# A change to a kernel

A Trainium2 kernel in Tile. Each change is traced through the code before it is run; then its result is given, and at the end why.

## The inputs

The reference program's inputs, by name, type and shape:

~~~text
x: float32 [4, 256, 256]
ctx_512: float32 [4, 256, 64]
g_xattn: float32 [2]
g_ffn: float32 [2]
L0_xattn_W_k: float32 [64, 64]
L0_xattn_b_k: float32 [64]
L0_xattn_ln_gamma: float32 [256]
L0_xattn_ln_beta: float32 [256]
L0_ffn_router_w: float32 [8, 256]
L0_ffn_gate_w: float32 [8, 688, 256]
L0_ffn_up_w: float32 [8, 688, 256]
L0_ffn_down_w: float32 [8, 256, 688]
L1_xattn_W: float32 [1, 128]
L1_xattn_b: float32 [1]
L1_ffn_gate_w: float32 [15, 256]
L1_ffn_w1: float32 [15, 176, 256]
L1_ffn_w2: float32 [15, 256, 176]
L1_ffn_w3: float32 [15, 176, 256]
L1_ffn_sw1: float32 [176, 256]
L1_ffn_sw2: float32 [256, 176]
L1_ffn_sw3: float32 [176, 256]
~~~

## The kernel

This version passes the check below. Parts that the changes do not touch are left out, as marked.

~~~python
from contextlib import ExitStack
from itertools import islice
import concourse.bass as bass
import concourse.tile as tile
from concourse import mybir
from concourse.masks import make_identity
from concourse._compat import with_exitstack
F32 = mybir.dt.float32
BF16 = mybir.dt.bfloat16
F16 = mybir.dt.float16
I32 = mybir.dt.int32
U32 = mybir.dt.uint32
AF = mybir.ActivationFunctionType
ALU = mybir.AluOpType
AX = mybir.AxisListType
ENG = mybir.EngineType
P = 128
REM = 48
OFF = 64
CW = OFF + REM
HALF = (P - 1) / 2
ROUND = 1.5 * P * 2**23
TIE = 15 * P
SYNC = mybir.DependencyInfo(mybir.DependencyClass.Sync, mybir.DependencyReason.DATA)
# ... lines 25 to 45 left out
):
    nc = tc.nc
    B, S, H = x.shape
    D = ctxT.shape[0]
    T = B * S
    NT = T // P
    NH = 2
    TH = NT // NH
    HW = TH * P
    NHC = H // P
    NJ = S // P
    P_ASEM = 0.6
    E0, E1 = rw0.shape[2], rw1.shape[2]
    EM = max(E0, E1)
    NSM = max(-(-E * (A + C) // P) for E, (A, C) in ((E0, ROOM0), (E1, ROOM1)))
    const = ctx.enter_context(tc.tile_pool(name="const", bufs=1))
    wpool = ctx.enter_context(tc.tile_pool(name="w", bufs=1))
    rows_in = ctx.enter_context(tc.tile_pool(name="rows", bufs=1))
    small = ctx.enter_context(tc.tile_pool(name="small", bufs=2))
    dram = ctx.enter_context(tc.tile_pool(name="scratch", bufs=1, space=bass.MemoryType.DRAM))
    psum = ctx.enter_context(tc.tile_pool(name="psum", bufs=2, space=bass.MemoryType.PSUM))
    def mm_tile(name):
        return psum.tile([P, 512], F32, tag="mm", name=name, bufs=4)
    def tp_tile(name):
        return psum.tile([P, 512], F32, tag="tp", name=name, bufs=2)
    xs, xb = [], []
    for b in range(B):
        xt = const.tile([P, NJ, H], F32, tag=f"x{b}", name=f"x{b}")
        nc.sync.dma_start(out=xt, in_=x[b].rearrange("(p i) h -> p i h", i=NJ))
        xb.append(xt)
        xs += [xt[:, i, :] for i in range(NJ)]
    def weights(gu, dn, layout, name):
        cols, chunks = gu.shape[-1], dn.shape[2]
        size = {"g": 2 * NHC * cols, "d": chunks * H}
        out = {}
        for region, held in layout:
            wt = wpool.tile([P, sum(size[k] for k, _ in held)], F32, tag=region, name=f"{name}_{region}")
            at = 0
            for k, r in held:
                v = wt[:, at : at + size[k]]
                at += size[k]
                if k == "g":
                    nc.sync.dma_start(out=v, in_=gu[r].rearrange("p s c f -> p (s c f)"))
                    out[k, r] = v.rearrange("p (s c f) -> p s c f", s=2, c=NHC)
                else:
                    nc.sync.dma_start(out=v, in_=dn[r].rearrange("p n h -> p (n h)"))
                    out[k, r] = v.rearrange("p (n h) -> p n h", n=chunks)
        return out, (chunks - 1) // 2
    w0 = weights(gu0, dn0, [(f"{side}{r}", [(side, r)]) for r in range(E0 // 2) for side in "gd"], "w0")
    g_sb = const.tile([P, 4], F32, tag="gates", name="g_sb")
    rw0_sb = const.tile([P, NHC, E0], F32, tag="rw0", name="rw0_sb")
    rw1_sb = const.tile([P, NHC, E1], F32, tag="rw1", name="rw1_sb")
    ident = const.tile([P, P], F32, tag="ident", name="ident")
    make_identity(nc, ident)
    eps_x = const.tile([P, 1], F32, tag="eps_x", name="eps_x")
    nc.vector.memset(eps_x, 1e-5)
    rev = const.tile([P, EM], F32, tag="rev", name="rev")
    nc.gpsimd.iota(rev, pattern=[[-1, EM]], base=EM, channel_multiplier=0, allow_small_or_imprecise_dtypes=True)
    ones = const.tile([P, P], BF16, tag="ones", name="ones")
    nc.gpsimd.memset(ones, 1.0)
    before = const.tile([P, P], BF16, tag="before", name="before")
    nc.gpsimd.affine_select(
        out=before, in_=ones, pattern=[[1, P]], compare_op=ALU.is_gt, fill=0.0, base=0, channel_multiplier=-1
    )
    iota = const.tile([P, P], F16, tag="iota", name="iota")
    nc.gpsimd.iota(iota, pattern=[[1, P]], base=0, channel_multiplier=0, allow_small_or_imprecise_dtypes=True)
    thr = const.tile([P, NSM], F32, tag="thr", name="thr")
    nc.gpsimd.iota(thr, pattern=[[P, NSM]], base=0, channel_multiplier=0, allow_small_or_imprecise_dtypes=True)
    nth = const.tile([P, 2, NT], F32, tag="nth", name="nth")
# ... lines 115 to 122 left out
    for E, (A, C) in ((E0, ROOM0), (E1, ROOM1)):
        first = const.tile([P, E], F32, tag=f"first{E}", name=f"first{E}")
        nc.gpsimd.iota(first, pattern=[[A, E]], base=0, channel_multiplier=0, allow_small_or_imprecise_dtypes=True)
        extra = const.tile([P, E], F32, tag=f"extra{E}", name=f"extra{E}")
        nc.gpsimd.iota(
            extra, pattern=[[C - A, E]], base=E * A - A, channel_multiplier=0, allow_small_or_imprecise_dtypes=True
        )
        nc.gpsimd.tensor_scalar(first, first, HALF, None, ALU.subtract)
        places.append((first, extra))
    sigs = []
    xns = [dram.tile([T, H], F32, name=f"xn{n}") for n in range(2)]
    ys = [dram.tile([2 * T, H], F32, name=f"y{n}") for n in range(2)]
    tg = const.tile([P, 4], F32, tag="tg", name="tg")
    tg_x0, tg_x1, tg_f0, tg_f1 = (tg[:, n : n + 1] for n in range(4))
    c_sig = const.tile([P, 1], F32, tag="c_sig", name="c_sig")
    c_adj = const.tile([P, 1], F32, tag="c_adj", name="c_adj")
    def pair(q):
        return slice(2 * q, 2 * q + 2)
    def attend(xn, xnT, rw_sb, E, held):
        cT = held.tile([D + 1, T], F32, tag="cT", name="cT")
        nc.gpsimd.memset(cT[D : D + 1, :], 1.0)
        wk_sb = held.tile([D + 1, D], F32, tag="wk", name="wk_sb")
        nc.scalar.dma_start(out=g_sb, in_=gates.partition_broadcast(P))
        nc.scalar.dma_start(out=wk_sb, in_=wk)
        for h in range(2):
            nc.scalar.dma_start(out=cT[0:D, bass.ts(h, T // 2)], in_=ctxT[:, bass.ts(h, T // 2)])
        stack = ExitStack()
        work = stack.enter_context(tc.tile_pool(name="attn", bufs=2))
        gam = work.tile([P, S], F32, tag="gam", name="gam", bufs=1)
        nc.scalar.dma_start(out=gam, in_=gamma.partition_broadcast(P))
        bet = work.tile([P, S], F32, tag="bet", name="bet", bufs=1)
        nc.scalar.dma_start(out=bet, in_=beta.partition_broadcast(P))
        nc.scalar.dma_start(out=rw0_sb, in_=rw0)
        wij_sb = held.tile([D, 2], F32, tag="wij", name="wij_sb")
        nc.scalar.dma_start(out=wij_sb, in_=w_ij)
        bij_sb = held.tile([P, 1], F32, tag="bij", name="bij_sb")
        nc.scalar.dma_start(out=bij_sb, in_=b_ij.partition_broadcast(P))
        nc.scalar.dma_start(out=rw1_sb, in_=rw1)
        nc.scalar.activation(tg, g_sb, AF.Tanh)
        nc.scalar.preload_act_table_set("natural_log_exp_and_others")
        nc.gpsimd.tensor_scalar(gam, gam, -1.0, None, ALU.mult)
        nc.gpsimd.tensor_scalar(bet, bet, -1.0, None, ALU.mult)
        mx = work.tile([P, NT, 2], F32, tag="mx", name="mx", bufs=1)
        ex = work.tile([P, NT], F32, tag="ex", name="ex", bufs=1)
        ssq = work.tile([P, NT], F32, tag="ssq", name="ssq", bufs=1)
        rs = work.tile([P, NT], F32, tag="rs", name="rs", bufs=1)
        low = work.tile([P, NT], F32, tag="low", name="low", bufs=1)
        den = work.tile([P, NT], F32, tag="aden", name="aden", bufs=1)
        my = work.tile([P, NT, 2], F32, tag="my", name="my", bufs=1)
        ry = work.tile([P, NT], F32, tag="ry", name="ry", bufs=1)
        by = work.tile([P, NT], F32, tag="by", name="by", bufs=1)
        kvc = work.tile([D, T], F32, tag="kvc", name="kvc", bufs=1)
        lp = psum.tile([P, H], F32, tag="y", name="lp")
        kps, tps, xTs, grams, scores, zs = {}, {}, {}, {}, {}, {}
        def stats(src, to):
            st = small.tile([P, 6], F32, tag="st", name="st", bufs=4)
            n = src.shape[0]
            nc.vector.bn_stats(st[:n], src)
            nc.vector.bn_aggr(to, st[:n])
        def x_stats(b):
            for t in (2 * b, 2 * b + 1):
                stats(xs[t], mx[:, t, :])
            nc.gpsimd.tensor_scalar(
                ex[:, pair(b)], mx[:, pair(b), 1], 1e-6 * S, 1e-6 * S * 1e-5, ALU.mult, ALU.add
            )
        def flip(src, b, to):
            to[b] = tp_tile("tp")
            for k in range(2):
                for c in range(NHC):
                    nc.tensor.transpose(to[b][:, (c * 2 + k) * P : (c * 2 + k + 1) * P], src(k, c), ident)
        def flip_x(b):
            flip(lambda k, c: xs[2 * b + k][:, bass.ts(c, P)], b, tps)
        def lay_x(b):
            xTs[b] = work.tile([P, NHC, 2 * P], F32, tag="xT", name="xT")
            nc.scalar.copy(xTs[b].rearrange("p c t -> p (c t)"), tps.pop(b))
        def keys(h):
            kps[h] = mm_tile("kp")
            nc.tensor.matmul(kps[h][:D, :], lhsT=wk_sb, rhs=cT[:, bass.ts(h, 2 * S)], start=True, stop=True)
        def center(b):
            kp = kps[b // 2][:D, b % 2 * S : (b % 2 + 1) * S]
            mk = small.tile([D, 2], F32, tag="mk", name="mk", bufs=2)
            stats(kp, mk)
            nc.vector.tensor_scalar(kvc[:, bass.ts(b, S)], kp, mk[:, 0:1], None, ALU.subtract)
        def gram(b):
            tps[b, "g"] = tp_tile("gram")
            k = kvc[:, bass.ts(b, S)]
            for c in range(NHC):
                nc.tensor.matmul(
                    tps[b, "g"][:, bass.ts(c, S)], lhsT=k[:, bass.ts(c, P)], rhs=k, start=True, stop=True
                )
        def lay_gram(b):
            grams[b] = work.tile([P, NHC, S], F32, tag="gram", name="gram")
            nc.scalar.copy(grams[b].rearrange("p c t -> p (c t)"), tps.pop((b, "g")))
        def score(b):
            for k in range(2):
                s = mm_tile("score")[:, :S]
                scores[2 * b + k] = s
                for c in range(NHC):
                    nc.tensor.matmul(
                        s, lhsT=xTs[b][:, c, bass.ts(k, P)], rhs=grams[b][:, c, :], start=(c == 0), stop=(c == NHC - 1)
                    )
        def square(b):
            for t in (2 * b, 2 * b + 1):
                junk = work.tile([P, S], BF16, tag="junk", name="junk", bufs=1)
                nc.scalar.activation(
                    junk, scores[t], AF.Square, scale=float(S) ** -0.5, accum_out=ssq[:, t : t + 1]
                )
        def root(b, v, to):
            y = small.tile([P, 2], F32, tag="nr_y", name="nr_y", bufs=3)
            nc.scalar.activation(y, v, AF.Ln)
            nc.scalar.activation(y, y, AF.Exp, scale=-0.5)
            q = small.tile([P, 2], F32, tag="nr_q", name="nr_q", bufs=3)
            nc.gpsimd.tensor_tensor(q, y, y, ALU.mult)
            nc.gpsimd.tensor_tensor(q, q, v, ALU.mult)
            nc.gpsimd.tensor_scalar(q, q, -0.5, 1.5, ALU.mult, ALU.add)
            nc.gpsimd.tensor_tensor(to[:, pair(b)], y, q, ALU.mult)
        def scale_s(b):
            v = small.tile([P, 2], F32, tag="nr_v", name="nr_v", bufs=3)
            nc.gpsimd.tensor_tensor(v, ssq[:, pair(b)], ex[:, pair(b)], ALU.add)
            root(b, v, rs)
        def scaled(b):
            for t in (2 * b, 2 * b + 1):
                zs[t] = work.tile([P, S], F32, tag="z", name="z", bufs=4)
                nc.vector.scalar_tensor_tensor(zs[t], scores.pop(t), rs[:, t : t + 1], gam, ALU.mult, ALU.mult)
                nc.vector.tensor_tensor_reduce(
                    zs[t], zs[t], bet, 1.0, 3e38, ALU.add, ALU.min, low[:, t : t + 1]
                )
        def expo(b):
            for t in (2 * b, 2 * b + 1):
                nc.scalar.activation(
                    zs[t], zs[t], AF.Exp, bias=low[:, t : t + 1], scale=-1.0, accum_out=den[:, t : t + 1]
                )
        def attended(b):
            rd = small.tile([P, 2], F32, tag="rd", name="rd", bufs=2)
            nc.vector.reciprocal(rd, den[:, pair(b)])
            nc.vector.tensor_scalar(rd, rd, tg_x0, None, ALU.mult)
            for k, t in enumerate((2 * b, 2 * b + 1)):
                nc.vector.scalar_tensor_tensor(xs[t], zs.pop(t), rd[:, k : k + 1], xs[t], ALU.mult, ALU.add)
        def y_stats(b):
            for t in (2 * b, 2 * b + 1):
                stats(xs[t], my[:, t, :])
        def scale_y(b):
            v = small.tile([P, 2], F32, tag="nr_v", name="nr_v", bufs=3)
            nc.gpsimd.tensor_scalar(v, my[:, pair(b), 1], 1e-5, None, ALU.add)
            root(b, v, ry)
            nc.gpsimd.tensor_tensor(by[:, pair(b)], my[:, pair(b), 0], ry[:, pair(b)], ALU.mult)
            nc.gpsimd.tensor_scalar(by[:, pair(b)], by[:, pair(b)], -1.0, None, ALU.mult)
        def normal(b):
            for t in (2 * b, 2 * b + 1):
                if t == NT - 1:
                    nc.vector.tensor_scalar(
                        xn[:, t, :], xs[t], ry[:, t : t + 1], by[:, t : t + 1], ALU.mult, ALU.add
                    )
                else:
                    nc.scalar.activation(
                        xn[:, t, :], xs[t], AF.Identity, bias=by[:, t : t + 1], scale=ry[:, t : t + 1]
                    )
                keep(0, xn, t)
        def flip_y(b):
            flip(lambda k, c: xn[:, 2 * b + k, bass.ts(c, P)], b, tps)
        def lay_y(b):
            tv = tps.pop(b).rearrange("p (c t) -> p c t", c=NHC)
            dst = xnT[:, :, b * 2 * P : (b + 1) * 2 * P]
            if b == B - 1:
                nc.scalar.copy(dst[:, 0], tv[:, 0])
                nc.vector.tensor_copy(dst[:, 1], tv[:, 1])
            else:
                nc.vector.tensor_copy(dst, tv)
        def choose(b):
            logits_of(b, lp, xnT, rw_sb, E)
        for f, a in (
            (flip_x, 0), (lay_x, 0), (x_stats, 0), (keys, 0), (flip_x, 1), (lay_x, 1), (center, 0), (center, 1),
            (keys, 1), (x_stats, 1), (gram, 0), (lay_gram, 0), (gram, 1), (lay_gram, 1), (center, 2), (center, 3),
            (score, 0), (square, 0), (scale_s, 0), (x_stats, 2), (score, 1), (square, 1), (scale_s, 1),
            (x_stats, 3), (flip_x, 2), (lay_x, 2), (gram, 2), (lay_gram, 2),
            (scaled, 0), (expo, 0), (score, 2), (scaled, 1), (square, 2), (scale_s, 2),
            (flip_x, 3), (expo, 1), (lay_x, 3), (gram, 3), (lay_gram, 3),
            (attended, 0), (y_stats, 0), (score, 3), (scaled, 2), (square, 3), (scale_s, 3), (scale_y, 0), (normal, 0),
            (expo, 2), (attended, 1), (y_stats, 1), (flip_y, 0), (lay_y, 0), (choose, 0),
            (scaled, 3), (scale_y, 1), (normal, 1), (expo, 3), (attended, 2), (y_stats, 2),
            (flip_y, 1), (lay_y, 1), (choose, 1), (scale_y, 2), (normal, 2),
            (attended, 3), (y_stats, 3), (scale_y, 3), (flip_y, 2), (lay_y, 2), (normal, 3), (flip_y, 3),
            (choose, 2), (lay_y, 3), (choose, 3),
        ):
            f(a)
        stack.close()
        si_p = {}
        def own_scores():
            nc.vector.tensor_scalar(c_sig, tg_x1, P_ASEM, None, ALU.mult)
            nc.vector.tensor_scalar(c_adj, tg_x1, 1.0 - P_ASEM, None, ALU.mult)
            si_p[0] = mm_tile("si_p")
            for t in range(NT):
                nc.tensor.matmul(
                    si_p[0][:, t : t + 1],
                    lhsT=cT[0:D, t // NJ * S + t % NJ : (t // NJ + 1) * S : NJ],
                    rhs=wij_sb[:, 0:1],
                    start=True,
                    stop=True,
                )
        def sigmoids():
            si = held.tile([P, NT], F32, tag="si", name="si")
            nc.vector.tensor_scalar(si, si_p[0][:, :NT], bij_sb, None, ALU.add)
            wj_bc = held.tile([D, P], F32, tag="wj_bc", name="wj_bc")
            nc.vector.tensor_copy(wj_bc, wij_sb[:, 1:2].to_broadcast([D, P]))
            for h in range(2):
                sj = mm_tile("sj")
                nc.tensor.matmul(sj, lhsT=wj_bc, rhs=cT[0:D, bass.ts(h, 2 * S)], start=True, stop=True)
                for k in range(2 * NJ):
                    t = h * 2 * NJ + k
                    sg = const.tile([P, S], F32, tag=f"sig{t}", name=f"sig{t}")
# ... lines 333 to 335 left out
    def bc(v, E):
        return v.unsqueeze(2).to_broadcast([P, NT, E])
    def first_max(v, E, oh, work):
        m = small.tile([P, NT], F32, tag="m", name="m", bufs=2)
        nc.vector.tensor_reduce(m, v, AX.X, ALU.max)
        nc.vector.tensor_tensor(oh, v, bc(m, E), ALU.is_equal)
        sc = work.tile([P, NT, E], F32, tag="sc", name="sc")
        nc.vector.tensor_tensor(
            sc, oh, rev[:, :E].unsqueeze(1).to_broadcast([P, NT, E]), ALU.mult
        )
        ms = work.tile([P, NT], F32, tag="ms", name="ms")
        nc.vector.tensor_reduce(ms, sc, AX.X, ALU.max)
        nc.vector.tensor_tensor(oh, sc, bc(ms, E), ALU.is_equal)
        return m
    def top2(lg, E, oh, work):
        m1 = first_max(lg, E, oh[:, 0], work)
        rest = work.tile([P, NT, E], F32, tag="rest", name="rest")
        nc.vector.scalar_tensor_tensor(rest, oh[:, 0], -1e30, lg, ALU.mult, ALU.add)
        return m1, first_max(rest, E, oh[:, 1], work)
    def top2_distinct(lp, E, oh, both, work):
        m1 = small.tile([P, NT], F32, tag="m1", name="m1", bufs=2)
        nc.vector.tensor_reduce(m1, lp, AX.X, ALU.max)
        nc.vector.tensor_tensor(oh[:, 0], lp, bc(m1, E), ALU.is_equal)
        rest = work.tile([P, NT, E], F32, tag="rest", name="rest")
        nc.vector.scalar_tensor_tensor(rest, oh[:, 0], -1e30, lp, ALU.mult, ALU.add)
        m2 = small.tile([P, NT], F32, tag="m2", name="m2", bufs=2)
        nc.vector.tensor_reduce(m2, rest, AX.X, ALU.max)
        nc.vector.tensor_tensor(both, lp, bc(m2, E), ALU.is_ge)
        return m1, m2, lambda: nc.vector.tensor_tensor(oh[:, 1], rest, bc(m2, E), ALU.is_equal)
    def weigh0(lg, m1, m2, pk, work):
        d = work.tile([P, NT], F32, tag="d0", name="d0")
        e2 = work.tile([P, NT], F32, tag="e2", name="e2")
        den = work.tile([P, NT], F32, tag="den0", name="den0")
        def exps():
            nc.vector.tensor_tensor(d, m2, m1, ALU.subtract)
            nc.scalar.activation(e2, d, AF.Exp)
        def shares():
            nc.vector.tensor_scalar(den, e2, 1.0, None, ALU.add)
            nc.vector.reciprocal(den, den)
            nc.vector.tensor_scalar(pk[:, 0, :], den, tg_f0, None, ALU.mult)
            nc.vector.tensor_tensor(pk[:, 1, :], e2, pk[:, 0, :], ALU.mult)
        return [exps, shares]
    def weigh1(lg, m1, m2, pk, work):
        E = E1
        d = work.tile([P, NT], F32, tag="d1", name="d1")
        pr = work.tile([P, NT, E], F32, tag="pr", name="pr")
        e2 = work.tile([P, NT], F32, tag="e21", name="e21")
        den = work.tile([P, NT], F32, tag="den1", name="den1")
        def exps():
            nc.vector.tensor_tensor(lg, lg, bc(m1, E), ALU.subtract)
            nc.vector.tensor_tensor(d, m2, m1, ALU.subtract)
            nc.scalar.activation(pr, lg, AF.Exp)
            nc.scalar.activation(e2, d, AF.Exp)
        def shares():
            nc.vector.tensor_reduce(den, pr, AX.X, ALU.add)
            nc.vector.reciprocal(den, den)
            nc.vector.tensor_scalar(pk[:, 0, :], den, tg_f1, None, ALU.mult)
            nc.vector.tensor_tensor(pk[:, 1, :], e2, pk[:, 0, :], ALU.mult)
        return [exps, shares]
    def dispatch(lp, oh, n, E, A, C, NS, idx_in, idx_out, most, work, fill):
        both = work.tile([P, NT + 1, E], BF16, tag="both", name="both")
# ... lines 397 to 413 left out
        excess = work.tile([1, 2], F32, tag="excess", name="excess")
        odd = work.tile([1, E], F32, tag="odd", name="odd")
# ... lines 416 to 421 left out
        row = work.tile([P, NT, E], F32, tag="row", name="row")
        nc.vector.tensor_tensor(row, rank, first, ALU.add)
        far = work.tile([P, NT, E], F32, tag="far", name="far")
        nc.vector.scalar_tensor_tensor(far, rank, float(A), extra, ALU.is_ge, ALU.mult)
        nc.vector.tensor_tensor(row, row, far, ALU.add)
        own = work.tile([P, 2, NT, E], F32, tag="own", name="own")
        nc.vector.tensor_tensor(own, oh, row.unsqueeze(1).to_broadcast([P, 2, NT, E]), ALU.mult)
        dest = work.tile([P, 2 * NT], F32, tag="dest", name="dest")
        nc.vector.tensor_reduce(dest, own.rearrange("p k t e -> p (k t) e"), AX.X, ALU.add)
        sf = work.tile([P, 2 * NT], F32, tag="sf", name="sf")
        nc.vector.tensor_scalar(sf, dest, ROUND, ROUND, ALU.add, ALU.subtract)
        jf = work.tile([P, 2 * NT], F32, tag="jf", name="jf")
        nc.vector.scalar_tensor_tensor(jf, dest, HALF, sf, ALU.add, ALU.subtract)
        mark = work.tile([P, 2 * NT, NS], F16, tag="mark", name="mark")
# ... lines 436 to 445 left out
        for m in range(2 * NT):
            am = work.tile([P, P], F16, tag="am", name="am", bufs=6)
# ... lines 448 to 454 left out
    def gate_up_steps(x, w, e, nf, a, work):
# ... lines 456 to 458 left out
        def sl_tile():
            return work.tile([P, n], F32, tag=f"sl{n}", name="sl")
        def whole(f):
            col = CW + (j * nf + f) * P
            ps = []
            for side in range(2):
                pt = mm_tile("gu")[:, :n]
                for c in range(NHC):
                    nc.tensor.matmul(
                        pt, lhsT=g[:, side, c, col : col + P], rhs=x[:, c, :], start=(c == 0), stop=(c == NHC - 1)
                    )
                ps.append(pt)
            kept[f] = sl_tile(), ps[1]
            nc.scalar.activation(kept[f][0], ps[0], AF.Silu)
        def whole_product(f):
            sl, up = kept.pop(f)
            nc.vector.tensor_tensor(a[:, f, :], sl, up, ALU.mult)
# ... lines 476 to 490 left out
        def rest_product():
            sl, pt = kept.pop(nf)
            r = slice(j * OFF, j * OFF + REM)
            nc.vector.tensor_tensor(a[r, nf, :], sl[:REM], pt[OFF : OFF + REM, :n], ALU.mult)
        steps = [(lambda f=f: whole(f), lambda f=f: whole_product(f)) for f in range(nf)]
        return steps + [(rest, rest_product)]
    def gate_up(x, w, e, nf, a, work, between=lambda: None):
        for mm, product in gate_up_steps(x, w, e, nf, a, work):
            mm()
            product()
            between()
    def down(y, parts, w, nf):
        whole = len(parts) == 1
        at = 0
        places_in_y = []
        for _, _, cols in parts:
# ... lines 507 to 520 left out
    def y_tile():
        return psum.tile([P, H], F32, tag="y", name="y")
    def sorted_picks(n, w, nf, E, A, C, NS, idx_in, idx_out, meanwhile):
        G = P // C
        scatters = []
        straight = G == 2
        with tc.tile_pool(name=f"slots{n}", bufs=2, reuse_waits="tile") as work:
            acts = [work.tile([P, nf + 1, A + C], F32, tag=f"a{k}", name=f"a{k}", bufs=1) for k in range(4 if straight else 2)]
            tails = None
            if not straight:
                tails = work.tile([P, nf + 1, P], F32, tag="tails", name="tails", bufs=1)
            def gathered(s):
                xg = rows_in.tile([P, H], F32, tag="xg", name="xg", bufs=5)
                nc.gpsimd.indirect_dma_start(
                    out=xg,
                    out_offset=None,
                    in_=xns[n],
                    in_offset=bass.IndirectOffsetOnAxis(ap=idx_in[:, s : s + 1].bitcast(U32), axis=0),
                )
                return xg
            def turned(xg):
                tp = tp_tile("tpx")
                for c in range(NHC):
                    nc.tensor.transpose(tp[:, bass.ts(c, P)], xg[:, bass.ts(c, P)], ident)
                return tp[:, : NHC * P].rearrange("p (c t) -> p c t", c=NHC)
            def returned(s, y, rows):
                yo = work.tile([P, H], F32, tag="yo", name="yo", bufs=5 if straight else 3)
# ... lines 548 to 559 left out
            def fetch(e):
                if e % G == 0:
                    rows_of[e, "tail"] = gathered(E * A // P + e // G)
                for b in range(A // P):
                    rows_of[e, b] = gathered(e * A // P + b)
            def load_steps(e):
                def shared_slot():
                    tp = turned(rows_of.pop((e, "tail")))
                    for q in range(min(G, E - e)):
                        xe[e + q] = work.tile([P, NHC, A + C], F32, tag="xe", name="xe", bufs=G + 2)
                        nc.vector.tensor_copy(xe[e + q][:, :, A:], tp[:, :, q * C : (q + 1) * C])
                def own_slot(b):
                    nc.vector.tensor_copy(xe[e][:, :, b * P : (b + 1) * P], turned(rows_of.pop((e, b))))
                steps = [shared_slot] if e % G == 0 else []
                return steps + [lambda b=b: own_slot(b) for b in range(A // P)]
# ... lines 575 to 628 left out
    def all_rows(n, w, nf, E, oh):
        with tc.tile_pool(name=f"dense{n}", bufs=2) as work:
            xn = work.tile([P, NT, H], F32, tag="xn", name="xn_d", bufs=1)
            nc.gpsimd.dma_start(out=xn, in_=xns[n].rearrange("(p t) h -> p t h", t=NT))
            acc = work.tile([P, NT, 2, H], F32, tag="acc", name="acc", bufs=1)
            nc.vector.memset(acc, 0.0)
            acts = [work.tile([P, nf + 1, 256], F32, tag=f"a{k}", name="a_d", bufs=1) for k in range(2)]
            for a in acts:
                nc.vector.memset(a[:, nf, :], 0.0)
            for h in range(T // 256):
                xnT = work.tile([P, NHC, 256], F32, tag="xnT", name="xnT_d", bufs=1)
# ... lines 640 to 658 left out
    def returns(n, scatters, work, bufs):
        tiles = []
        yv = ys[n].rearrange("(p t k) h -> t p k h", t=NT, k=2)
        for t in range(NT):
            yt = work.tile([P, 2, H], F32, tag="yt", name="yt", bufs=bufs)
            ld = (nc.sync, nc.scalar)[t % 2].dma_start(out=yt, in_=yv[t])
            for sc in scatters:
                tc.add_manual_dep(ld.ins, sc.ins.name, SYNC, reason="its rows may come from any slot")
            tiles.append(yt)
        return tiles
    def logits_of(q, lp, xnT, rw_sb, E):
        for t in (2 * q, 2 * q + 1):
            for c in range(NHC):
                nc.tensor.matmul(
                    lp[:, t * E : (t + 1) * E],
                    lhsT=xnT[:, c, bass.ts(t, P)],
                    rhs=rw_sb[:, c, :],
                    start=(c == 0),
                    stop=(c == NHC - 1),
                )
    def keep(n, xn, t):
        nc.sync.dma_start(out=xns[n].rearrange("(p t) h -> t p h", t=NT)[t], in_=xn[:, t, :])
    def diagonals(pk, dg):
        def one(t, k):
            nc.scalar.activation(dg[:, k, t, :], ident, AF.Copy, scale=pk[:, k, t : t + 1])
        return [lambda t=t, k=k: one(t, k) for t in range(NT) for k in range(2)]
    def mix(scatters, dg, xn, xnT, rw_sb, E, work, mw):
        yts = returns(0, scatters, mw, NT)
        mv = work.tile([P, NT, 2], F32, tag="mv_x", name="mv_x")
        sd = work.tile([P, NT], F32, tag="sd_x", name="sd_x")
        r = work.tile([P, NT], F32, tag="r_x", name="r_x")
        s = work.tile([P, NT], F32, tag="s_x", name="s_x")
        mz = work.tile([P, NT, 2], F32, tag="mv_z", name="mv_z")
        sz = work.tile([P, NT], F32, tag="sd_z", name="sd_z")
        rz = work.tile([P, NT], F32, tag="r_z", name="r_z")
        bz = work.tile([P, NT], F32, tag="b_z", name="b_z")
        lp = psum.tile([P, H], F32, tag="y", name="lp")
        sums, turned = {}, {}
        def add(t):
            sums[t] = mm_tile("sum")[:, :H]
            for k, (lhsT, rhs) in enumerate(
                ((ident, xs[t]), (dg[:, 0, t, :], yts[t][:, 0, :]), (dg[:, 1, t, :], yts[t][:, 1, :]))
            ):
                nc.tensor.matmul(sums[t], lhsT=lhsT, rhs=rhs, start=(k == 0), stop=(k == 2))
        def stats(src, to, t):
            st = work.tile([P, 6], F32, tag="st", name="st_m", bufs=4)
            nc.vector.bn_stats(st, src)
            nc.vector.bn_aggr(to[:, t, :], st)
        def dev_x(q):
            nc.scalar.activation(sd[:, pair(q)], mv[:, pair(q), 1], AF.Sqrt, bias=eps_x)
        def scale_x(q):
            nc.vector.reciprocal(r[:, pair(q)], sd[:, pair(q)])
            nc.vector.tensor_scalar(s[:, pair(q)], r[:, pair(q)], c_adj, 1.0, ALU.mult, ALU.add)
        def mixed(t):
            nc.vector.scalar_tensor_tensor(xs[t], sums[t], s[:, t : t + 1], sigs[t], ALU.mult, ALU.add)
        def dev_z(q):
            nc.scalar.activation(sz[:, pair(q)], mz[:, pair(q), 1], AF.Sqrt, bias=eps_x)
        def scale_z(q):
            nc.vector.reciprocal(rz[:, pair(q)], sz[:, pair(q)])
            nc.vector.scalar_tensor_tensor(
                bz[:, pair(q)], mz[:, pair(q), 0], -1.0, rz[:, pair(q)], ALU.mult, ALU.mult
            )
        def normal(t):
            if t == NT - 1:
                nc.vector.tensor_scalar(
                    xn[:, t, :], xs[t], mz[:, t, 0:1], rz[:, t : t + 1], ALU.subtract, ALU.mult
                )
            else:
                nc.scalar.activation(
                    xn[:, t, :], xs[t], AF.Identity, bias=bz[:, t : t + 1], scale=rz[:, t : t + 1]
                )
            keep(1, xn, t)
        def turn(q):
            turned[q] = tp_tile("tpm")
            for k in range(2):
                for c in range(NHC):
                    nc.tensor.transpose(
                        turned[q][:, (c * 2 + k) * P : (c * 2 + k + 1) * P], xn[:, 2 * q + k, bass.ts(c, P)], ident
                    )
        def lay(q):
            tv = turned.pop(q).rearrange("p (c t) -> p c t", c=NHC)
            dst = xnT[:, :, q * 2 * P : (q + 1) * 2 * P]
            if q == NT // 2 - 1:
                nc.scalar.copy(dst[:, 0], tv[:, 0])
                nc.vector.tensor_copy(dst[:, 1], tv[:, 1])
            elif q == NT // 2 - 2:
                nc.vector.tensor_copy(dst, tv)
            else:
                nc.scalar.copy(dst, tv)
        def choose(q):
            logits_of(q, lp, xnT, rw_sb, E)
        def sx(t):
            stats(sums[t], mv, t)
        def sz_(t):
            stats(xs[t], mz, t)
        for f, a in (
            (add, 0), (add, 1), (add, 2), (add, 3),
            (sx, 0), (sx, 1), (dev_x, 0), (sx, 2), (scale_x, 0), (mixed, 0), (mixed, 1), (add, 4), (add, 5),
            (sx, 3), (dev_x, 1), (sz_, 0), (sz_, 1), (dev_z, 0), (scale_x, 1), (mixed, 2), (mixed, 3),
            (add, 6), (add, 7), (scale_z, 0), (normal, 0), (normal, 1),
            (sx, 4), (sx, 5), (dev_x, 2), (sz_, 2), (sz_, 3), (dev_z, 1), (turn, 0), (lay, 0), (choose, 0),
            (scale_x, 2), (mixed, 4), (mixed, 5), (scale_z, 1), (normal, 2), (normal, 3),
            (sx, 6), (sx, 7), (dev_x, 3), (sz_, 4), (sz_, 5), (dev_z, 2), (turn, 1), (lay, 1), (choose, 1),
            (scale_x, 3), (mixed, 6), (mixed, 7), (scale_z, 2), (normal, 4), (normal, 5),
            (sz_, 6), (sz_, 7), (dev_z, 3), (turn, 2), (scale_z, 3), (normal, 6), (normal, 7), (lay, 2),
# ... lines 764 to 766 left out
        def last_term():
            b = work.tile([P, NT], F32, tag="b_x", name="b_x")
            nc.vector.scalar_tensor_tensor(b, mv[:, :, 0], -1.0, r, ALU.mult, ALU.mult)
            nc.vector.tensor_scalar(b, b, c_adj, None, ALU.mult)
            for t in range(NT):
                nc.scalar.activation(xs[t], xs[t], AF.Identity, bias=b[:, t : t + 1])
        return lp, last_term, [[], [], []]
    def experts(n, w, E, room, rw_sb, weigh, before_it, shared=None):
        w, nf = w
        A, C = room
        NS = -(-E * (A + C) // P)
        pk = small.tile([P, 2, NT], F32, tag="pk", name=f"pk{n}", bufs=1)
        oh = small.tile([P, 2, NT, E], F32, tag=f"oh{n}", name=f"oh{n}", bufs=1)
        idx_in = small.tile([P, NSM], I32, tag="idx_in", name="idx_in", bufs=1)
        idx_out = small.tile([P, NSM], I32, tag="idx_out", name="idx_out", bufs=1)
        most = small.tile([1, 1], I32, tag="most", name="most", bufs=1)
        lg = small.tile([P, NT, E], F32, tag=f"lg{n}", name=f"lg{n}", bufs=1)
        with (
            tc.tile_pool(name=f"norm{n}", bufs=1) as norm,
            tc.manual_schedule(engines={ENG.PE, ENG.Activation, ENG.DVE}),
        ):
            xn = norm.tile([P, NT, H], F32, tag="xn", name="xn_f")
            xnT = norm.tile([P, NHC, T], F32, tag="xnT", name="xnT_f")
            lp, later, fills = before_it(xn, xnT, rw_sb, E, norm)
            with (
                tc.tile_pool(name=f"route{n}", bufs=1, reuse_waits="tile") as work,
                tc.tile_pool(name=f"shared{n}", bufs=2, reuse_waits="tile") as sh,
            ):
                if shared is not None:
                    acts = [sh.tile([P, nf + 1, HW], F32, tag="a", name="a_s") for _ in range(NH)]
                    for a in acts:
                        nc.gpsimd.memset(a[:, nf, :], 0.0)
                    steps = [
                        gate_up_steps(xnT[:, :, h * HW : (h + 1) * HW], w, shared, nf, acts[h], sh)
                        for h in range(NH)
                    ]
                    (g0, r0), (g1, r1) = steps
                    fills = [[g0[0]], [r0[0], g0[1], g1[0]], [r1[0], r0[1], g1[1], r1[1]]]
                def fill(k):
                    for step in fills[k]:
                        step()
# ... lines 808 to 814 left out
                if shared is not None:
                    for t in range(NT):
                        h, k = divmod(t, TH)
                        y = y_tile()
                        down(y, [(shared, acts[h], slice(k * P, (k + 1) * P))], w, nf)
                        nc.vector.scalar_tensor_tensor(xs[t], y, tg_f1, xs[t], ALU.mult, ALU.add)
        dg = None
        if n == 0:
            dg = const.tile([P, 2, NT, P], F32, tag="dg", name="dg")
        with tc.tile_pool(name=f"weigh{n}", bufs=1, reuse_waits="tile") as work:
            behind = []
            if n == 0:
                behind = diagonals(pk, dg) + [
                    lambda sg=sg: nc.vector.tensor_scalar(sg, sg, c_sig, None, ALU.mult) for sg in sigs
                ]
            held = nc.values_load(
                most[0:1, 0:1], min_val=0, max_val=2**26, skip_runtime_bounds_check_because="a count of tokens"
            )
            with tc.If(held <= A + C) as fits, tc.manual_schedule(engines={ENG.PE, ENG.Activation, ENG.DVE}):
                aside = weigh(lg, m1, m2, pk, work) + behind
                scatters = sorted_picks(n, w, nf, E, A, C, NS, idx_in, idx_out, aside)
# ... lines 836 to 841 left out
    scatters, _, dg = experts(0, w0, E0, ROOM0, rw0_sb, weigh0, attend)
# ... lines 843 to 854 left out
    def mixed_norm(xn, xnT, rw_sb, E, work):
        with tc.tile_pool(name="mix", bufs=1) as mw:
            return mix(scatters, dg, xn, xnT, rw_sb, E, work, mw)
    scatters1, pk, _ = experts(1, w1, E1, ROOM1, rw1_sb, weigh1, mixed_norm, E1)
    with tc.tile_pool(name="back", bufs=1) as work:
# ... lines 860 to 870 left out
def _pack(gate, up, down):
    import numpy as np
    E, F, H = gate.shape
# ... lines 874 to 878 left out
        for side, w in enumerate((gate, up)):
# ... lines 880 to 888 left out
def kernel(**inputs):
# ... lines 890 to 893 left out
    D = v["ctx_512"].shape[-1]
    H = v["x"].shape[-1]
    def rows(w):
        return w.T.reshape(H // P, P, -1).transpose(1, 0, 2)
    gu0, dn0 = _pack(v["L0_ffn_gate_w"], v["L0_ffn_up_w"], v["L0_ffn_down_w"])
# ... lines 899 to 921 left out
    for name, a in given.items():
        a = np.ascontiguousarray(a)
        arrays[f"in_{name}_dram"] = a
        args.append(
            nc.dram_tensor(
# ... lines 927 to 929 left out
    args.append(nc.dram_tensor("out_dram", v["x"].shape, F32, kind="ExternalOutput").ap())
# ... lines 931 to 935 left out
~~~

## The check

Each version is built for the chip and then run in the instruction-level simulator with its race detector on. The run must end, and the outputs must be finite and agree with the reference within bounds. A version can fail by a data race, a semaphore race, a deadlock, NaN or inf, wrong values, a read of memory that it has not written, or a refusal by the build. The simulator fills memory that was never written with NaN and refuses most reads of bytes that still belong to an earlier tile. Tile gives a tile its slot at its first write; tiles of one tag take their slots in the order in which the code first writes them, while other ready work may be reordered; a deadlock over slots is found when the kernel is built.

## Change 1, to the kernel above

~~~diff
--- before.py
+++ after.py
@@ -68,12 +68,16 @@
         return psum.tile([P, 512], F32, tag="mm", name=name, bufs=4)
     def tp_tile(name):
         return psum.tile([P, 512], F32, tag="tp", name=name, bufs=2)
+    early = ExitStack()
+    cT = early.enter_context(tc.tile_pool(name="ctx", bufs=1)).tile([D + 1, T], F32, tag="cT", name="cT")
     xs, xb = [], []
     for b in range(B):
         xt = const.tile([P, NJ, H], F32, tag=f"x{b}", name=f"x{b}")
         nc.sync.dma_start(out=xt, in_=x[b].rearrange("(p i) h -> p i h", i=NJ))
         xb.append(xt)
         xs += [xt[:, i, :] for i in range(NJ)]
+        if b < 2:
+            nc.sync.dma_start(out=cT[0:D, bass.ts(b, T // 2)], in_=ctxT[:, bass.ts(b, T // 2)])
     def weights(gu, dn, layout, name):
         cols, chunks = gu.shape[-1], dn.shape[2]
         size = {"g": 2 * NHC * cols, "d": chunks * H}
@@ -91,7 +95,9 @@
                     nc.sync.dma_start(out=v, in_=dn[r].rearrange("p n h -> p (n h)"))
                     out[k, r] = v.rearrange("p (n h) -> p n h", n=chunks)
         return out, (chunks - 1) // 2
-    w0 = weights(gu0, dn0, [(f"{side}{r}", [(side, r)]) for r in range(E0 // 2) for side in "gd"], "w0")
+    def weights0(pairs):
+        return weights(gu0, dn0, [(f"{side}{r}", [(side, r)]) for r in pairs for side in "gd"], "w0")
+    w0 = weights0(range(E0 // 2 - 1))
     g_sb = const.tile([P, 4], F32, tag="gates", name="g_sb")
     rw0_sb = const.tile([P, NHC, E0], F32, tag="rw0", name="rw0_sb")
     rw1_sb = const.tile([P, NHC, E1], F32, tag="rw1", name="rw1_sb")
@@ -136,16 +142,14 @@
     tg_x0, tg_x1, tg_f0, tg_f1 = (tg[:, n : n + 1] for n in range(4))
     c_sig = const.tile([P, 1], F32, tag="c_sig", name="c_sig")
     c_adj = const.tile([P, 1], F32, tag="c_adj", name="c_adj")
+    ry = const.tile([P, NT], F32, tag="ry", name="ry")
     def pair(q):
         return slice(2 * q, 2 * q + 2)
     def attend(xn, xnT, rw_sb, E, held):
-        cT = held.tile([D + 1, T], F32, tag="cT", name="cT")
         nc.gpsimd.memset(cT[D : D + 1, :], 1.0)
         wk_sb = held.tile([D + 1, D], F32, tag="wk", name="wk_sb")
+        nc.scalar.dma_start(out=wk_sb, in_=wk)
         nc.scalar.dma_start(out=g_sb, in_=gates.partition_broadcast(P))
-        nc.scalar.dma_start(out=wk_sb, in_=wk)
-        for h in range(2):
-            nc.scalar.dma_start(out=cT[0:D, bass.ts(h, T // 2)], in_=ctxT[:, bass.ts(h, T // 2)])
         stack = ExitStack()
         work = stack.enter_context(tc.tile_pool(name="attn", bufs=2))
         gam = work.tile([P, S], F32, tag="gam", name="gam", bufs=1)
@@ -154,14 +158,17 @@
         nc.scalar.dma_start(out=bet, in_=beta.partition_broadcast(P))
         nc.scalar.dma_start(out=rw0_sb, in_=rw0)
         wij_sb = held.tile([D, 2], F32, tag="wij", name="wij_sb")
-        nc.scalar.dma_start(out=wij_sb, in_=w_ij)
+        nc.gpsimd.dma_start(out=wij_sb, in_=w_ij)
         bij_sb = held.tile([P, 1], F32, tag="bij", name="bij_sb")
-        nc.scalar.dma_start(out=bij_sb, in_=b_ij.partition_broadcast(P))
-        nc.scalar.dma_start(out=rw1_sb, in_=rw1)
+        nc.gpsimd.dma_start(out=bij_sb, in_=b_ij.partition_broadcast(P))
+        nc.gpsimd.dma_start(out=rw1_sb, in_=rw1)
         nc.scalar.activation(tg, g_sb, AF.Tanh)
         nc.scalar.preload_act_table_set("natural_log_exp_and_others")
         nc.gpsimd.tensor_scalar(gam, gam, -1.0, None, ALU.mult)
         nc.gpsimd.tensor_scalar(bet, bet, -1.0, None, ALU.mult)
+        part = work.tile([P, P], F32, tag="part", name="part", bufs=1)
+        nc.gpsimd.memset(part, 1.0 / H)
+        rwc = held.tile([P, NHC, E], F32, tag="rwc", name="rwc")
         mx = work.tile([P, NT, 2], F32, tag="mx", name="mx", bufs=1)
         ex = work.tile([P, NT], F32, tag="ex", name="ex", bufs=1)
         ssq = work.tile([P, NT], F32, tag="ssq", name="ssq", bufs=1)
@@ -169,11 +176,10 @@
         low = work.tile([P, NT], F32, tag="low", name="low", bufs=1)
         den = work.tile([P, NT], F32, tag="aden", name="aden", bufs=1)
         my = work.tile([P, NT, 2], F32, tag="my", name="my", bufs=1)
-        ry = work.tile([P, NT], F32, tag="ry", name="ry", bufs=1)
         by = work.tile([P, NT], F32, tag="by", name="by", bufs=1)
         kvc = work.tile([D, T], F32, tag="kvc", name="kvc", bufs=1)
         lp = psum.tile([P, H], F32, tag="y", name="lp")
-        kps, tps, xTs, grams, scores, zs = {}, {}, {}, {}, {}, {}
+        kps, tps, xTs, yTs, gps, grams, scores, vs, ys_, zs = ({} for _ in range(10))
         def stats(src, to):
             st = small.tile([P, 6], F32, tag="st", name="st", bufs=4)
             n = src.shape[0]
@@ -195,6 +201,13 @@
         def lay_x(b):
             xTs[b] = work.tile([P, NHC, 2 * P], F32, tag="xT", name="xT")
             nc.scalar.copy(xTs[b].rearrange("p c t -> p (c t)"), tps.pop(b))
+        def router():
+            mp = tp_tile("mp")
+            for c in range(NHC):
+                nc.tensor.matmul(mp[:, :E], lhsT=part, rhs=rw_sb[:, c, :], start=(c == 0), stop=(c == NHC - 1))
+            nc.vector.tensor_tensor(
+                rwc, rw_sb, mp[:, :E].unsqueeze(1).to_broadcast([P, NHC, E]), ALU.subtract
+            )
         def keys(h):
             kps[h] = mm_tile("kp")
             nc.tensor.matmul(kps[h][:D, :], lhsT=wk_sb, rhs=cT[:, bass.ts(h, 2 * S)], start=True, stop=True)
@@ -204,18 +217,17 @@
             stats(kp, mk)
             nc.vector.tensor_scalar(kvc[:, bass.ts(b, S)], kp, mk[:, 0:1], None, ALU.subtract)
         def gram(b):
-            tps[b, "g"] = tp_tile("gram")
+            gps[b] = mm_tile("gram")
             k = kvc[:, bass.ts(b, S)]
             for c in range(NHC):
-                nc.tensor.matmul(
-                    tps[b, "g"][:, bass.ts(c, S)], lhsT=k[:, bass.ts(c, P)], rhs=k, start=True, stop=True
-                )
+                nc.tensor.matmul(gps[b][:, bass.ts(c, S)], lhsT=k[:, bass.ts(c, P)], rhs=k, start=True, stop=True)
         def lay_gram(b):
             grams[b] = work.tile([P, NHC, S], F32, tag="gram", name="gram")
-            nc.scalar.copy(grams[b].rearrange("p c t -> p (c t)"), tps.pop((b, "g")))
+            nc.scalar.copy(grams[b].rearrange("p c t -> p (c t)"), gps.pop(b))
         def score(b):
+            both = mm_tile("score")
             for k in range(2):
-                s = mm_tile("score")[:, :S]
+                s = both[:, bass.ts(k, S)]
                 scores[2 * b + k] = s
                 for c in range(NHC):
                     nc.tensor.matmul(
@@ -227,19 +239,20 @@
                 nc.scalar.activation(
                     junk, scores[t], AF.Square, scale=float(S) ** -0.5, accum_out=ssq[:, t : t + 1]
                 )
-        def root(b, v, to):
-            y = small.tile([P, 2], F32, tag="nr_y", name="nr_y", bufs=3)
+        def rough_root(v):
+            y = small.tile([P, 2], F32, tag="nr_y", name="nr_y", bufs=4)
             nc.scalar.activation(y, v, AF.Ln)
             nc.scalar.activation(y, y, AF.Exp, scale=-0.5)
-            q = small.tile([P, 2], F32, tag="nr_q", name="nr_q", bufs=3)
-            nc.gpsimd.tensor_tensor(q, y, y, ALU.mult)
-            nc.gpsimd.tensor_tensor(q, q, v, ALU.mult)
-            nc.gpsimd.tensor_scalar(q, q, -0.5, 1.5, ALU.mult, ALU.add)
-            nc.gpsimd.tensor_tensor(to[:, pair(b)], y, q, ALU.mult)
-        def scale_s(b):
-            v = small.tile([P, 2], F32, tag="nr_v", name="nr_v", bufs=3)
-            nc.gpsimd.tensor_tensor(v, ssq[:, pair(b)], ex[:, pair(b)], ALU.add)
-            root(b, v, rs)
+            return y
+        def root_s(b):
+            vs[b] = small.tile([P, 2], F32, tag="nr_v", name="nr_v", bufs=4)
+            nc.vector.tensor_tensor(vs[b], ssq[:, pair(b)], ex[:, pair(b)], ALU.add)
+            ys_[b] = rough_root(vs[b])
+        def newton(b):
+            q = small.tile([P, 2], F32, tag="nr_q", name="nr_q", bufs=2)
+            nc.vector.tensor_tensor(q, ys_[b], ys_[b], ALU.mult)
+            nc.vector.scalar_tensor_tensor(q, q, -0.5, vs[b], ALU.mult, ALU.mult)
+            nc.vector.scalar_tensor_tensor(rs[:, pair(b)], q, 1.5, ys_[b], ALU.add, ALU.mult)
         def scaled(b):
             for t in (2 * b, 2 * b + 1):
                 zs[t] = work.tile([P, S], F32, tag="z", name="z", bufs=4)
@@ -262,49 +275,50 @@
             for t in (2 * b, 2 * b + 1):
                 stats(xs[t], my[:, t, :])
         def scale_y(b):
-            v = small.tile([P, 2], F32, tag="nr_v", name="nr_v", bufs=3)
+            v = small.tile([P, 2], F32, tag="ny_v", name="ny_v", bufs=3)
             nc.gpsimd.tensor_scalar(v, my[:, pair(b), 1], 1e-5, None, ALU.add)
-            root(b, v, ry)
+            y = rough_root(v)
+            q = small.tile([P, 2], F32, tag="ny_q", name="ny_q", bufs=3)
+            nc.gpsimd.tensor_tensor(q, y, y, ALU.mult)
+            nc.gpsimd.tensor_tensor(q, q, v, ALU.mult)
+            nc.gpsimd.tensor_scalar(q, q, -0.5, 1.5, ALU.mult, ALU.add)
+            nc.gpsimd.tensor_tensor(ry[:, pair(b)], y, q, ALU.mult)
             nc.gpsimd.tensor_tensor(by[:, pair(b)], my[:, pair(b), 0], ry[:, pair(b)], ALU.mult)
             nc.gpsimd.tensor_scalar(by[:, pair(b)], by[:, pair(b)], -1.0, None, ALU.mult)
         def normal(b):
             for t in (2 * b, 2 * b + 1):
-                if t == NT - 1:
-                    nc.vector.tensor_scalar(
-                        xn[:, t, :], xs[t], ry[:, t : t + 1], by[:, t : t + 1], ALU.mult, ALU.add
-                    )
-                else:
-                    nc.scalar.activation(
-                        xn[:, t, :], xs[t], AF.Identity, bias=by[:, t : t + 1], scale=ry[:, t : t + 1]
-                    )
+                nc.scalar.activation(
+                    xn[:, t, :], xs[t], AF.Identity, bias=by[:, t : t + 1], scale=ry[:, t : t + 1]
+                )
                 keep(0, xn, t)
         def flip_y(b):
-            flip(lambda k, c: xn[:, 2 * b + k, bass.ts(c, P)], b, tps)
+            flip(lambda k, c: xs[2 * b + k][:, bass.ts(c, P)], b, tps)
         def lay_y(b):
+            yTs[b] = work.tile([P, NHC, 2 * P], F32, tag="yT", name="yT")
             tv = tps.pop(b).rearrange("p (c t) -> p c t", c=NHC)
-            dst = xnT[:, :, b * 2 * P : (b + 1) * 2 * P]
             if b == B - 1:
-                nc.scalar.copy(dst[:, 0], tv[:, 0])
-                nc.vector.tensor_copy(dst[:, 1], tv[:, 1])
+                nc.scalar.copy(yTs[b][:, 0], tv[:, 0])
+                nc.vector.tensor_copy(yTs[b][:, 1], tv[:, 1])
             else:
-                nc.vector.tensor_copy(dst, tv)
+                nc.scalar.copy(yTs[b], tv)
         def choose(b):
-            logits_of(b, lp, xnT, rw_sb, E)
-        for f, a in (
-            (flip_x, 0), (lay_x, 0), (x_stats, 0), (keys, 0), (flip_x, 1), (lay_x, 1), (center, 0), (center, 1),
-            (keys, 1), (x_stats, 1), (gram, 0), (lay_gram, 0), (gram, 1), (lay_gram, 1), (center, 2), (center, 3),
-            (score, 0), (square, 0), (scale_s, 0), (x_stats, 2), (score, 1), (square, 1), (scale_s, 1),
-            (x_stats, 3), (flip_x, 2), (lay_x, 2), (gram, 2), (lay_gram, 2),
-            (scaled, 0), (expo, 0), (score, 2), (scaled, 1), (square, 2), (scale_s, 2),
-            (flip_x, 3), (expo, 1), (lay_x, 3), (gram, 3), (lay_gram, 3),
-            (attended, 0), (y_stats, 0), (score, 3), (scaled, 2), (square, 3), (scale_s, 3), (scale_y, 0), (normal, 0),
-            (expo, 2), (attended, 1), (y_stats, 1), (flip_y, 0), (lay_y, 0), (choose, 0),
-            (scaled, 3), (scale_y, 1), (normal, 1), (expo, 3), (attended, 2), (y_stats, 2),
-            (flip_y, 1), (lay_y, 1), (choose, 1), (scale_y, 2), (normal, 2),
-            (attended, 3), (y_stats, 3), (scale_y, 3), (flip_y, 2), (lay_y, 2), (normal, 3), (flip_y, 3),
-            (choose, 2), (lay_y, 3), (choose, 3),
+            logits_of(b, lp, yTs.pop(b), rwc, E)
+        for f, *a in (
+            (flip_x, 0), (router,), (x_stats, 0), (flip_x, 1), (lay_x, 0), (x_stats, 1), (keys, 0), (lay_x, 1),
+            (x_stats, 2), (keys, 1), (center, 0), (flip_x, 2), (center, 1), (gram, 0), (lay_x, 2),
+            (center, 2), (gram, 1), (lay_gram, 0), (center, 3), (score, 0), (lay_gram, 1), (x_stats, 3),
+            (score, 1), (square, 0), (gram, 2), (root_s, 0), (square, 1), (newton, 0), (flip_x, 3),
+            (scaled, 0), (gram, 3), (lay_gram, 2), (root_s, 1), (score, 2), (lay_gram, 3), (newton, 1),
+            (expo, 0), (scaled, 1), (square, 2), (attended, 0), (lay_x, 3), (root_s, 2), (score, 3),
+            (expo, 1), (newton, 2), (flip_y, 0), (scaled, 2), (square, 3), (lay_y, 0), (attended, 1),
+            (root_s, 3), (choose, 0), (expo, 2), (newton, 3), (y_stats, 0), (flip_y, 1), (scaled, 3),
+            (lay_y, 1), (scale_y, 0), (choose, 1), (attended, 2), (expo, 3), (flip_y, 2), (normal, 0),
+            (attended, 3), (lay_y, 2), (y_stats, 1), (choose, 2), (y_stats, 2), (scale_y, 1), (flip_y, 3),
+            (y_stats, 3), (scale_y, 2), (lay_y, 3), (normal, 1), (choose, 3), (normal, 2), (scale_y, 3),
+            (normal, 3),
         ):
-            f(a)
+            f(*a)
+        w0[0].update(weights0([E0 // 2 - 1])[0])
         stack.close()
         si_p = {}
         def own_scores():
@@ -368,6 +382,7 @@
         den = work.tile([P, NT], F32, tag="den0", name="den0")
         def exps():
             nc.vector.tensor_tensor(d, m2, m1, ALU.subtract)
+            nc.vector.tensor_tensor(d, d, ry, ALU.mult)
             nc.scalar.activation(e2, d, AF.Exp)
         def shares():
             nc.vector.tensor_scalar(den, e2, 1.0, None, ALU.add)
@@ -666,12 +681,13 @@
                 tc.add_manual_dep(ld.ins, sc.ins.name, SYNC, reason="its rows may come from any slot")
             tiles.append(yt)
         return tiles
-    def logits_of(q, lp, xnT, rw_sb, E):
-        for t in (2 * q, 2 * q + 1):
+    def logits_of(q, lp, xT, rw_sb, E):
+        for k in range(2):
+            t = 2 * q + k
             for c in range(NHC):
                 nc.tensor.matmul(
                     lp[:, t * E : (t + 1) * E],
-                    lhsT=xnT[:, c, bass.ts(t, P)],
+                    lhsT=xT[:, c, bass.ts(k, P)],
                     rhs=rw_sb[:, c, :],
                     start=(c == 0),
                     stop=(c == NHC - 1),
@@ -746,7 +762,7 @@
             else:
                 nc.scalar.copy(dst, tv)
         def choose(q):
-            logits_of(q, lp, xnT, rw_sb, E)
+            logits_of(q, lp, xnT[:, :, q * 2 * P : (q + 1) * 2 * P], rw_sb, E)
         def sx(t):
             stats(sums[t], mv, t)
         def sz_(t):
@@ -783,10 +799,10 @@
         lg = small.tile([P, NT, E], F32, tag=f"lg{n}", name=f"lg{n}", bufs=1)
         with (
             tc.tile_pool(name=f"norm{n}", bufs=1) as norm,
-            tc.manual_schedule(engines={ENG.PE, ENG.Activation, ENG.DVE}),
+            tc.manual_schedule(engines={ENG.PE, ENG.Activation, ENG.DVE, ENG.SP}),
         ):
             xn = norm.tile([P, NT, H], F32, tag="xn", name="xn_f")
-            xnT = norm.tile([P, NHC, T], F32, tag="xnT", name="xnT_f")
+            xnT = norm.tile([P, NHC, T], F32, tag="xnT", name="xnT_f") if n else None
             lp, later, fills = before_it(xn, xnT, rw_sb, E, norm)
             with (
                 tc.tile_pool(name=f"route{n}", bufs=1, reuse_waits="tile") as work,
@@ -820,6 +836,7 @@
                         nc.vector.scalar_tensor_tensor(xs[t], y, tg_f1, xs[t], ALU.mult, ALU.add)
         dg = None
         if n == 0:
+            early.close()
             dg = const.tile([P, 2, NT, P], F32, tag="dg", name="dg")
         with tc.tile_pool(name=f"weigh{n}", bufs=1, reuse_waits="tile") as work:
             behind = []
~~~

### Trace

1. The diff, hunk by hunk.
- `cT` moves to a pool `ctx` held by `early`. Its two halves are loaded on SP after `x0` and `x1`.
- `weights0` splits the w0 loads: pairs 0 to E0//2-2 load first, the last pair after the attention list.
- `ry` moves to `const`. `wk` is loaded ahead of `gates` on the scalar queue; `w_ij`, `b_ij` and `rw1` move to gpsimd.
- `part`, `rwc` and `router` are new. `router` uses one `tp` PSUM tile.
- `gram` moves from tag `tp` to `mm`. `score` uses one `mm` tile for both halves.
- `root` becomes `rough_root`, `root_s` and `newton`. `scale_y` gets tags `ny_v` and `ny_q`.
- `normal` is all ACT. `flip_y` reads `xs`, `lay_y` writes `yT`, and `choose` reads `yTs` and `rwc`.
- The list of (function, b) is reordered. `weigh0` multiplies `d` by `ry`. `logits_of` indexes by `k`.
- ENG.SP joins the manual schedule, `xnT` exists only for n=1, and `early.close()` follows the norm pool.

2. Sizes. The list runs b from 0 to 3, so B=4. `NHC * 2 * P` columns of a [P,512] PSUM tile and the use of x as S-wide give NHC=2, S=256, H=256, T=1024 and NT=8.

3. `cT`. Who writes rows 0 to D-1 before `keys(0)`? The two SP DMAs do, with b=0 writing columns 0:512 and b=1 writing 512:1024. Row D comes from `nc.gpsimd.memset(cT[D : D + 1, :], 1.0)`. Closed: both are tracked writes. The pool closes after the norm and route pools, so last in, first out is kept.

4. Router arithmetic. `part` is 1/H on [P,P], and the sum over c gives the column mean of rw on every partition. `rwc` is rw minus that mean, so y·rwc equals (y-mean)·rw. The positive factor 1/std does not change the top two, and `weigh0` restores it through `nc.vector.tensor_tensor(d, d, ry, ALU.mult)`, both [P,NT]. The algebra holds. The VectorE op has one PSUM input, `mp`, which is legal.

5. `mm` slots, bufs=4. First writes: kp0, kp1, gram0, gram1, score0, score1, gram2, gram3, score2, score3. The fifth can take kp0's slot, read last by `center(1)`, which is listed before `(score, 0)`. The sixth can take kp1's or gram0's slot: `(center, 3)` and `(lay_gram, 0)` come before. gram2 can take the one of these that is left. gram3 can take gram1's, gone after `(lay_gram, 1)`. score2 can take score0's, popped by `(scaled, 0)` earlier. score3 can take score1's slot after `(scaled, 1)`, also earlier. No cycle arises here.

6. `tp` slots, bufs=2. flip_x0, mp, flip_x1: the third can use mp's slot after the router subtraction. Even if it took flip_x0's slot, it would wait for `lay_x(0)` on ACT, which waits for nothing of flip_x1. flip_x2 follows lay_x0 and lay_x1. flip_x3 follows lay_x2. flip_y0 follows lay_x3. Each flip_y from 1 to 3 follows the previous lay_y. Clean.

7. `z`, bufs=4. scaled0 and scaled1 fill four slots. scaled2 follows `(attended, 0)`, scaled3 follows `(attended, 1)`. Each attended follows its expo. Fine.

8. `xT`. `lay_x` makes `work.tile([P, NHC, 2 * P], F32, tag="xT", name="xT")` with no `bufs`, so it takes the pool's: `tc.tile_pool(name="attn", bufs=2)`, which the diff leaves alone. There are two slots. First trips: lay_x0 takes one, lay_x1 the other. lay_x2 needs one back. Who reads xT0? Only `score(0)`, through `lhsT=xTs[b][:, c, bass.ts(k, P)]`. Is `(score, 0)` ahead of `(lay_x, 2)`? The new list reads `(gram, 0), (lay_x, 2), (center, 2), (gram, 1), (lay_gram, 0), (center, 3), (score, 0)`. It is not.

9. Could score0 still run on PE while ACT waits in lay_x2? `score(0)` has `rhs=grams[b][:, c, :]`, and grams[0] is written by `nc.scalar.copy(grams[b]..., gps.pop(b))` in `lay_gram(0)`, on ACT. `lay_x` is also `nc.scalar.copy`. The block is under `tc.manual_schedule(engines={ENG.PE, ENG.Activation, ENG.DVE, ENG.SP})`, so ACT keeps the written order: lay_x0, lay_x1, lay_x2, lay_gram0. The chain is:
- lay_x2 waits for the release of xT0 (score0), or of xT1 (score1).
- score0 waits for grams[0], from lay_gram0.
- lay_gram0 is behind lay_x2 on ACT.
The other slot does not help: score1 needs lay_gram1, also later on ACT, and follows score0 on PE. The cycle is closed.

10. Compared with the old list: there `(lay_x, 2)` came after `(score, 0)` and `(score, 1)`, so both slots were released by earlier work. The reorder alone makes the cycle. No unseen line lies between these items, since `attend` is printed through this list.

11. Later trips, had it gone on: lay_x3 follows score0 and score1, so it would be free. `gram`, bufs=2: lay_gram2 follows score0 and score1, and lay_gram3 follows score2. `yT`, bufs=2: lay_y2 follows choose0, lay_y3 follows choose1. These close.

12. `nr_v` and `nr_y`. `nr_v` has 4 buffers for four `root_s` calls. `nr_y`, 4 buffers, serves four `root_s` and four `scale_y` tiles. The fifth, in scale_y0, needs ys_[0] free, last read by `newton(0)`, listed earlier. The later ones follow newton1 to newton3 likewise.

13. SP order: the `keep` stores wait for the ACT `normal` work, and the last w0 pair loads follow them; consumers of that pair are later. `w0[0].update` changes the same dict that `experts` unpacked. No second fault is seen. The left-out lines of dispatch and sigmoids do not bear on step 9.

14. Weighing. The slot cycle among lay_x2, score0 and lay_gram0 depends on no timing, since ACT and PE orders are fixed, and slots are resolved when the kernel is built. It comes before any value could be compared. The forecast is a deadlock over the two `xT` slots, expected to be found at build time.

Verdict before the run: it deadlocks (chance of passing: 3 in 100).

### Result

The version deadlocked.

~~~text
DeadlockException: Deadlock detected!
Tile xT_245 (needed by I-246, InstTensorCopy from kernel.py::203) is waiting for a slot of tag 'xT' (without tag= or offset=, a tile's tag is its name) of pool 'attn' (bufs=2); all of that tag's slots are held by xT_205, xT_216.
Tile w1_g0_3988 (needed by I-3989, InstDMACopy from kernel.py::92) is waiting for a slot of tag 'g0' of pool 'w' (bufs=1); all of that tag's slots are held by w0_g0_86.
Tile w1_g1_3993 (needed by I-3994, InstDMACopy from kernel.py::95) is waiting for a slot of tag 'g1' of pool 'w' (bufs=1); all of that tag's slots are held by w0_g1_90.
Tile w1_d0_3998 (needed by I-3999, InstDMACopy from kernel.py::95) is waiting for a slot of tag 'd0' of pool 'w' (bufs=1); all of that tag's slots are held by w0_d0_88.
Tile w1_d1_4001 (needed by I-4002, InstDMACopy from kernel.py::95) is waiting for a slot of tag 'd1' of pool 'w' (bufs=1); all of that tag's slots are held by w0_d1_92.
Tile w1_g2_4004 (needed by I-4005, InstDMACopy from kernel.py::92) is waiting for a slot of tag 'g2' of pool 'w' (bufs=1); all of that tag's slots are held by w0_g2_94.
If the tiles on a line above must be live at the same time, raise bufs= for their tag or give some of them another tag.
  line 948, in kernel: with tile.TileContext(nc) as tc:
~~~

## Trying a fix

Steps 8 and 9 found it: `xT_245`, wanted by I-246 at `kernel.py::203`, is the tile of `lay_x(2)`; `xT_205` and `xT_216` are those of trips 0 and 1. The five `w1` waits follow from the stall. Moving that trip behind `lay_gram(1)` needs no further slot.

~~~diff
--- before.py
+++ after.py
@@ -306,6 +306,6 @@
         for f, *a in (
             (flip_x, 0), (router,), (x_stats, 0), (flip_x, 1), (lay_x, 0), (x_stats, 1), (keys, 0), (lay_x, 1),
-            (x_stats, 2), (keys, 1), (center, 0), (flip_x, 2), (center, 1), (gram, 0), (lay_x, 2),
-            (center, 2), (gram, 1), (lay_gram, 0), (center, 3), (score, 0), (lay_gram, 1), (x_stats, 3),
+            (x_stats, 2), (keys, 1), (center, 0), (flip_x, 2), (center, 1), (gram, 0),
+            (center, 2), (gram, 1), (lay_gram, 0), (center, 3), (score, 0), (lay_gram, 1), (lay_x, 2), (x_stats, 3),
             (score, 1), (square, 0), (gram, 2), (root_s, 0), (square, 1), (newton, 0), (flip_x, 3),
             (scaled, 0), (gram, 3), (lay_gram, 2), (root_s, 1), (score, 2), (lay_gram, 3), (newton, 1),
~~~

ACT now runs `lay_gram(0)` before the third `xT` tile is wanted, so `score(0)` can finish and release the first. `flip_x(2)` holds one `tp` slot longer, but `flip_x(3)` comes later and has the other. No space is added, and `mm`, `z`, `yT` and `gram` keep their releases ahead of reuse. Left to chance are faults the deadlock hid: the deferred `w0` pair on SP, and values from the rescaled logits. Chance of passing: 84 in 100.

The patched version passed the check.

The run confirms that the reordered list builds and agrees with the reference; it was not run on a chip. The patch cures the cycle with two slots and gives up the early place of `lay_x(2)`, now behind `score(0)`. More `xT` slots would be another mend, at a cost in space. The patch changes no line that loads or reads `w1`, so its pass also shows that the five `w1` waits followed from the stall.

## Why change 1 failed

The rule comes from the code and the slot message: an engine kept in written order must not wait for a slot whose release needs that engine's own later work, directly or through another engine. Before the change the same two slots sufficed, because `(score, 0)` and `(score, 1)` stood before `(lay_x, 2)`. The cycle closes whatever the timing.

On a chip. The build stops while the instructions are being ordered, so no program exists and nothing reaches a chip.

The trace in hindsight. The forecast before the first run was right. Steps 8 and 9 decided it and hold; step 10 then found the old order that protected the slots. Step 2 inferred S, H and NHC rather than reading them, but the cycle needs none of them. The patched version moves only `(lay_x, 2)`, and its pass settles, for this check, the two doubts that the try left to chance. The deadlock hid no second fault that the check finds.

To carry over. When a hand-ordered list is rearranged under `tc.manual_schedule`, find for each tag the first writes beyond its `bufs` and the releases that can give each of them a slot. Then check that at least one such release does not need work queued later on the engine that waits for the slot.
